# A change to a kernel

A Trainium2 kernel in Tile for eight cores. Each change is traced through the code before it is run; then its result is given, and at the end why.

## The inputs

From the reference program:

~~~python
kernel_name = 'mk_xattn_ffn_d1_seqx_r8_9e0a65'
~~~

The reference program's inputs, by name, type and shape, before any split over the cores:

~~~text
x: bfloat16 [32, 56, 256]
ctx_1024: bfloat16 [32, 1500, 128]
L0_xattn_Wq: bfloat16 [256, 256]
L0_xattn_bq: bfloat16 [256]
L0_xattn_Wk: bfloat16 [128, 256]
L0_xattn_bk: bfloat16 [256]
L0_xattn_Wv: bfloat16 [128, 256]
L0_xattn_bv: bfloat16 [256]
L0_xattn_Wkv_dca: bfloat16 [128, 512]
L0_xattn_bkv_dca: bfloat16 [512]
L0_xattn_qn_w: bfloat16 [16]
L0_xattn_qn_b: bfloat16 [16]
L0_xattn_kn_w: bfloat16 [16]
L0_xattn_kn_b: bfloat16 [16]
L0_xattn_kn_dca_w: bfloat16 [16]
L0_xattn_kn_dca_b: bfloat16 [16]
L0_xattn_Wo: bfloat16 [256, 256]
L0_xattn_bo: bfloat16 [256]
L0_ffn_Wr: bfloat16 [256, 32]
L0_ffn_Wg: bfloat16 [32, 256, 176]
L0_ffn_Wu: bfloat16 [32, 256, 176]
L0_ffn_Wd: bfloat16 [32, 176, 256]
L0_ffn_Wsg: bfloat16 [256, 704]
L0_ffn_Wsu: bfloat16 [256, 704]
L0_ffn_Wsd: bfloat16 [704, 256]
L0_ffn_Wse: bfloat16 [256, 1]
~~~

## The kernel

This version passes the check below. Parts that the changes do not touch are left out, as marked.

~~~python
import numpy as np
import contextlib
import ml_dtypes
import concourse.bass as bass
from concourse import mybir
BF = mybir.dt.bfloat16
F32 = mybir.dt.float32
AF = mybir.ActivationFunctionType
ALU = mybir.AluOpType
AX = mybir.AxisListType
ALL8 = ("core_a", "core_b", "hbm")
G8 = [list(range(8))]
# ... lines 13 to 18 left out
def bc(ap, axis, n):
    sh = list(ap.shape)
    sh[axis] = n
    return ap.broadcast_to(sh)
# ... lines 23 to 37 left out
    for hf in range(2):
# ... lines 39 to 48 left out
    for hf in range(2):
# ... lines 50 to 64 left out
def kernel(tc, ins, outs):
    nc = tc.nc
    V, S, T, P = nc.vector, nc.scalar, nc.tensor, nc.gpsimd
    ET = mybir.EngineType
    W = {k.replace("L0_xattn_", "").replace("L0_ffn_", ""): v for k, v in ins.items()}
# ... lines 70 to 75 left out
    with contextlib.ExitStack() as es:
        cp = es.enter_context(tc.tile_pool(name="cp", bufs=1))
        wp = es.enter_context(tc.tile_pool(name="wp", bufs=2))
        ps_s = es.enter_context(tc.tile_pool(name="ps_s", bufs=2, space=bass.MemoryType.PSUM))
        ps_z = es.enter_context(tc.tile_pool(name="ps_z", bufs=1, space=bass.MemoryType.PSUM))
# ... lines 81 to 83 left out
        def wps(shape, dt=F32):
            return ps_w.tile(shape, dt, tag="w", name="w")
        def bps_(shape, dt=F32):
            return ps_b.tile(shape, dt, tag="b", name="b")
# ... lines 88 to 114 left out
        warm = cp.tile([128, 512], BF, name="warm")
        V.memset(warm[:], 0.0)
        V.memset(xt[32:64], 0.0)
        V.memset(xt[96:128], 0.0)
        eps6 = cp.tile([128, 1], F32, name="eps6")
# ... lines 120 to 125 stand in the diff
        V.memset(eighth[:], 0.125)
        V.memset(yT[:, :, 1488:1536], 0.0)
        V.memset(yd[:], 0.0)
        Vball = cp.tile([128, 2, 12, 16, 32], BF, name="Vball")
        Vb = [Vball[:, i] for i in range(2)]
# ... lines 131 to 133 left out
        P.dma_start(out=Wcat[:, 0, :], in_=W["Wk"][:, :])
        P.dma_start(out=Wcat[:, 1, :], in_=W["Wv"][:, :])
        for a in range(2):
            nc.scalar.dma_start(out=xt[64 * a : 64 * a + 56], in_=xj[bass.ds(pid_a, 1), a].rearrange("o t i c -> (o t) i c"))
        def load_y(j):
            src = ctx[bass.ds(pid_s + 8 * j, 1), :, :].rearrange("a t c -> (a t) c")
            nc.sync.dma_start_transpose(out=yT[:, j, 0:1408], in_=src[0:1408, :])
            nc.sync.dma_start_transpose(out=yT[:, j, 1408:1488], in_=src[1404:1484, :])
        load_y(0)
        S.preload_act_table_set("natural_log_exp_and_others")
        for hf, nm in ((0, "bk"), (1, "bv")):
            b2 = W[nm][:].rearrange("(h two d) -> two h d", two=2, d=16)
            P.dma_start(out=braw[:, hf : hf + 1], in_=b2[0].unsqueeze(2))
        P.dma_start(out=C[:, 0:nfirst], in_=cst_d[:, 0:nfirst])
        P.dma_start(out=Wq_t[:], in_=W["Wq"][:, :].rearrange("(k p) n -> p k n", p=128))
        P.dma_start(out=rows[:, 0, :], in_=W["bq"][:].unsqueeze(0))
        vecs = ("qn_w", "qn_b", "kn_w", "kn_dca_w")
        for i in range(4):
            nc.sync.dma_start(out=nvec[:, i : i + 1], in_=bc(W[vecs[i]][:].unsqueeze(0).unsqueeze(2), 0, 8))
        load_y(1)
        pid_v = nc.vector.partition_id()
        def warmup(n):
            wt = ps_b.tile([128, 512], F32, tag="b", name="b")
            for _ in range(n):
                mm(wt[:], warm[:, 0:128], warm[:], True, True)
        warmup(9)
        def late_loads_1():
# ... lines 161 to 163 left out
            nc.sync.dma_start(out=rows[:, 2, :], in_=W["bkv_dca"][0:256].unsqueeze(0))
        def late_loads_2():
            load_y(2)
            nc.sync.dma_start(out=rows[:, 1, :], in_=W["bo"][:].unsqueeze(0))
            nc.sync.dma_start(out=Wo_t[:], in_=W["Wo"][:, :].rearrange("(k p) n -> p k n", p=128))
            for hf, nm in ((0, "bk"), (1, "bv")):
                b2 = W[nm][:].rearrange("(h two d) -> two h d", two=2, d=16)
                nc.sync.dma_start(out=braw[:, 4 + hf : 5 + hf], in_=b2[1].unsqueeze(2))
            bd = W["bkv_dca"][:].rearrange("(k p) -> p k", p=128)
            nc.sync.dma_start(out=braw[:, 6:8], in_=bd[:, 2:4])
        def late_loads_3():
            load_y(3)
            nc.sync.dma_start(out=C[:, nfirst:], in_=cst_d[:, nfirst:])
            nc.sync.dma_start(out=wl[:], in_=bc(wl_d[bass.ds(pid_s, 1), :], 0, 128))
# ... lines 178 to 192 left out
        def wk_prep(hf):
            h8 = slice(8 * hf, 8 * hf + 8)
            V.reduce_sum(wmean[:, h8], wc4[:, h8, 0, :], axis=AX.X)
            V.tensor_scalar(wmean[:, h8], wmean[:, h8], 1.0 / 16, None, op0=ALU.mult)
            V.tensor_tensor(WKm[:, h8], wc4[:, h8, 0, :], bc(wmean[:, h8].unsqueeze(2), 2, 16), ALU.subtract)
# ... lines 198 to 201 left out
        qmask = cp.tile([128, 4, 4], F32, name="qmask")
        st = cp.tile([128, 2, 6], F32, name="qst")
        mv = cp.tile([128, 2, 2], F32, name="qmv")
        rs = cp.tile([128, 2], F32, name="qrs")
        xln = cp.tile([128, 2, 256], BF, name="xln")
        xlT = cp.tile([128, 2, 2, 128], BF, name="xlT")
# ... lines 208 to 215 stand in the diff
            mm(bps[:], cc("cent"), braw[:, 0:2], True, True)
            V.tensor_copy(bT[:], bps[:])
        qn = cp.tile([128, 2, 16, 16], F32, name="qn")
        QB = [cp.tile([128, 2, 4, 4, 56], BF if m == 0 else F32, name="QB%d" % m) for m in range(2)]
        hmq = cp.tile([128, 2, 2, 16], F32, name="hmq")
        tqs = cp.tile([128, 2, 2, 2, 64], F32, name="tqs")
        nsq = cp.tile([128, 2, 2], F32, name="nsq")
        nmax = cp.tile([128, 1], F32, name="nmax")
        ffc = cp.tile([128, 1], F32, name="ffc")
        flag_i = cp.tile([1, 1], mybir.dt.int32, name="flag_i")
        def coefs():
# ... lines 227 to 237 stand in the diff
        def xl_transpose(J, alloc):
            tp = alloc([128, 2, 128], BF)
# ... lines 240 to 257 stand in the diff
            src = tqs[:, J, :, j0 % 2 : j0 % 2 + nj, 0:56]
            if eng is S:
# ... lines 260 to 281 stand in the diff
            kst[j] = dict(
                kc=wp.tile([128, 2, 1536], BF, tag="kc", name="kc"),
                sq=wp.tile([128, 2, 1536], BF, tag="sq", name="sq", bufs=1),
            )
        def k_unit(j, c, hf, evac, sqeng, kp=None, nt=4):
            if kp is None:
                kp = wps([128, 512])[:]
            k_mm(j, c, hf, kp, nt)
            k_post(j, c, hf, evac, sqeng, kp)
        def k_mm(j, c, hf, kp, nt=1):
# ... lines 292 to 295 left out
        def k_post(j, c, hf, evac, sqeng, kp):
            d = kst[j]
            cs = slice(512 * c, 512 * c + 512)
            kc, sq = d["kc"], d["sq"]
            if evac == "v":
                V.tensor_scalar(kc[:, hf, cs], kp, bT[:, hf : hf + 1], None, op0=ALU.add)
            else:
                S.activation(kc[:, hf, cs], kp, AF.Identity, bias=bT[:, hf : hf + 1])
            if sqeng == "p":
                P.tensor_tensor(sq[:, hf, cs], kc[:, hf, cs], kc[:, hf, cs], ALU.mult)
            elif sqeng == "v":
                V.tensor_tensor(sq[:, hf, cs], kc[:, hf, cs], kc[:, hf, cs], ALU.mult)
            else:
                S.activation(sq[:, hf, cs], kp, AF.Square, bias=bT[:, hf : hf + 1])
        def k_var(j, chunks, alloc=wps):
            d = kst[j]
            o_ = cols["blkv"][0]
            vp = alloc([128, 512])
            d["vp"] = vp
            for hf in range(2):
                for n_, c in enumerate(chunks):
                    mm(vp[32 * n_ : 32 * n_ + 32, :], C[:, o_ + 32 * hf : o_ + 32 * hf + 32], d["sq"][:, hf, 512 * c : 512 * c + 512], hf == 0, hf == 1)
        def k_rstd(j, chunks):
# ... lines 319 to 323 left out
            S.activation(lnv[0:r], d["vp"][0:r], AF.Ln, bias=eps6[0:r, :])
            S.activation(rstd[0:r], lnv[0:r], AF.Exp, scale=-0.5)
        def k_rep(j, chunks):
            d = kst[j]
            d["rep"] = wp.tile([128, 2, 1536], BF, tag="rep", name="rep", bufs=1)
            for n_, c in enumerate(chunks):
                for hf in range(2):
                    src = d["rstd"][32 * n_ + 8 * hf : 32 * n_ + 8 * hf + 8, :]
                    nc.sync.dma_start(out=d["rep"][:, hf, 512 * c : 512 * c + 512], in_=bc(src.unsqueeze(1), 1, 16))
        def kn_alloc(j):
            kst[j]["kn"] = wp.tile([128, 2, 1536], BF, tag="kn", name="kn")
        def k_mul(j, c, hf, eng):
# ... lines 336 to 339 left out
            eng.tensor_tensor(d["kn"][:, hf, cs], d["kc"][:, hf, cs], d["rep"][:, hf, cs], ALU.mult)
        def v_unit(j, u, eng="v", nt=4):
            vb = Vb[j % 2]
            t = 2 * u
            vp = wps([128, 2, 256])
# ... lines 345 to 349 left out
            if t < 10:
                if eng == "v":
                    V.tensor_copy(vb[:, t : t + 2, :, 0:16], vv)
                else:
                    S.activation(vb[:, t : t + 2, :, 0:16], vv, AF.Copy)
            else:
                V.tensor_copy(vb[:, t, :, 0:16], vv[:, 0])
                V.tensor_scalar(vb[:, t + 1, :, 0:16], vv[:, 1], csc[:, 1:2], None, op0=ALU.mult)
        def vinit(i, lo, hi):
            P.memset(Vb[i][:, lo:hi, :, 16:32], 1.0)
        def vinit_last(i):
            P.tensor_copy(Vb[i][:, 11, :, 16:32], bc(bc(csc[:, 1:2].unsqueeze(2), 1, 16), 2, 16))
        stile, ptile, ztile = {}, {}, {}
        def qk(j, t, shift=None):
            s = sps([128, 2, 512])
            stile[j, t] = s
            if shift:
                for rg in range(2):
                    mm(s[:, rg, 0:448], shift[0], shift[1 + rg], True, False)
            kn = kst[j]["kn"]
            for hf in range(2):
                for rg in range(2):
                    r = slice(64 * rg, 64 * rg + 64)
                    mm(s[:, rg, 224 * hf : 224 * hf + 224], kn[r, hf, 128 * t : 128 * t + 128], QB[0][r, hf, j].rearrange("p a b -> p (a b)"), not shift, True)
# ... lines 374 to 380 stand in the diff
                ztile[j] = ps_z.tile([128, 4, 56], F32, tag="z", name="z")
            z = ztile[j]
            for i in range(4):
                rg, hf = i // 2, i % 2
                for g in range(4):
                    mm(z[32 * g : 32 * g + 32, i, :], vb[:, t, hf * 8 + rg * 4 + g, :], p[:, rg, 224 * hf + 56 * g : 224 * hf + 56 * g + 56], t == 0 and i == 0, t == 11)
        vd = cp.tile([128, 16, 32], F32, name="vd")
        kd = cp.tile([128, 16, 16], F32, name="kd")
        hmd = cp.tile([128, 2, 16], F32, name="hmd")
        ydT = cp.tile([128, 128], BF, name="ydT")
        kdT = cp.tile([128, 2, 128], F32, name="kdT")
        pd = cp.tile([128, 2, 448], F32, name="pd")
        def dca_prep():
            yp_ = bps_([128, 128], BF)
            T.transpose(yp_[:], yd[:], ident)
            V.tensor_copy(ydT[:], yp_[:])
            P.memset(vd[:, :, 16:32], 1.0)
            yield
            kv = bps_([128, 2, 256])
# ... lines 400 to 417 stand in the diff
                    mm(sd[32 * j : 32 * j + 32, 224 * hf : 224 * hf + 224], kdT[r, hf, 32 * j : 32 * j + 32], QB[1][r, hf, j].rearrange("p a b -> p (a b)"), True, True)
            return sd
        def dca_pv(z, j):
            r = slice(32 * j, 32 * j + 16)
            for i in range(4):
                rg, hf = i // 2, i % 2
                for g in range(4):
                    mm(z[32 * g : 32 * g + 32, i, :], vd[r, hf * 8 + rg * 4 + g, :], pd[r, rg, 224 * hf + 56 * g : 224 * hf + 56 * g + 56], True, True)
# ... lines 426 to 428 left out
        def startup():
            k_alloc(0)
            kp = [wps([128, 512]) for _ in range(2)]
# ... lines 432 to 434 left out
            V.bn_aggr(mv[:, 0], st[:, 0])
            P.tensor_copy(identf[:], ident)
            S.activation(rs[:, 0:1], mv[:, 0, 1:2], AF.Ln, bias=eps5[:])
            S.activation(rs[:, 0:1], rs[:, 0:1], AF.Exp, scale=-0.5)
            V.tensor_scalar(xln[:, 0, :], xt[:, 0, :], mv[:, 0, 0:1], rs[:, 0:1], op0=ALU.subtract, op1=ALU.mult)
            k_mm(0, 0, 0, kp[0][:])
            k_mm(0, 0, 1, kp[1][:])
            warmup(3)
            bps = ps_z.tile([128, 2], F32, tag="z", name="z")
            bias_cols(bps)
            xl_transpose(0, bps_)
# ... lines 446 to 452 stand in the diff
            k_var(0, (0,), lambda sh: ps_z.tile(sh, F32, tag="z", name="z"))
            k_post(0, 1, 0, "a", "p", kp2[:, 0, :])
            k_post(0, 1, 1, "a", "p", kp2[:, 1, :])
            kp3 = [wps([128, 512]) for _ in range(2)]
            for hf in range(2):
                k_mm(0, 2, hf, kp3[hf][:])
            warmup(3)
            next(q0)
            k_rstd(0, (0,))
            q_coefs()
            next(q0)
# ... lines 464 to 467 left out
            for hf in range(2):
                mm(rp[:, hf, :], C[0:32, o_ + 128 * hf : o_ + 128 * hf + 128], kst[0]["rstd"][0:32, :], True, True)
            for h4 in range(4):
                build_q(0, 0, 1, h4, V if h4 < 2 else S)
            for hf in range(2):
# ... lines 473 to 478 stand in the diff
            V.tensor_copy(csc[:], C[:, cols["scol"][0] : cols["scol"][0] + 3])
            vinit_last(0)
            for h4 in range(4):
                build_q(0, 1, 1, h4, P)
            P.memset(zs[:, :, :, 56:64], 1.0)
            P.memset(zs[:, :, :, 120:128], 1.0)
# ... lines 485 to 488 left out
        def chain(*gs):
            for g in gs:
                yield from g
        def q1_steps():
            V.tensor_scalar(xln[:, 1, :], xt[:, 1, :], mv[:, 1, 0:1], rs[:, 1:2], op0=ALU.subtract, op1=ALU.mult)
            yield
# ... lines 495 to 507 stand in the diff
                T.transpose(zt[:, i].rearrange("p a b -> p (a b)"), zsrc[:, i, :], identf[:])
            rd = wp.tile([128, 4, 4], F32, tag="rd", name="rd")
            V.reciprocal(rd[:], zt[:, :, :, 16])
            V.tensor_tensor(
                dst.rearrange("p (hf rg g d) -> p rg hf g d", hf=2, rg=2, g=4),
                zt[:, :, :, 0:16].rearrange("p (rg hf) g d -> p rg hf g d", rg=2),
                bc(rd[:].rearrange("p (rg hf) g -> p rg hf g", rg=2).unsqueeze(4), 4, 16),
# ... lines 515 to 524 stand in the diff
            for a in range(2):
                zd = bps_([128, 4, 56])
                dca_pv(zd, 2 * J + a)
                V.tensor_copy(zs[:, 1, :, 64 * a : 64 * a + 56], zd[:])
                yield
            normalise(zs[:, 1], cxd[:, J, :], bps_)
            yield
        def bias_steps():
            bvf = cp.tile([128, 2], F32, name="bvf")
            V.tensor_tensor(bvf[:], braw[:, 4:6], braw[:, 6:8], ALU.add)
            bvs = cp.tile([128, 2, 2], BF, name="bvs")
            V.tensor_copy(bvs[:, 0, :], bvf[:])
            V.tensor_tensor(bvs[:, 1, :], bvf[:], bvs[:, 0, :], ALU.subtract)
            yield
            bops = bps_([128, 256])
            for i in range(2):
                for k in range(2):
                    T.matmul(bops[:], bc(bvs[:, i, k : k + 1], 1, 128), Wo_t[:, k, :], start=(k == 0 and i == 0), stop=False)
            T.matmul(bops[:], onesr[0:1, :], rows[:, 1, :], start=False, stop=True)
            V.tensor_tensor(xBf[:], bc(bops[:].unsqueeze(1), 1, 2), xt[:], ALU.add)
            yield
        def wlo_steps():
            V.tensor_copy(wlf[:], wl[:])
            for r in range(8):
                V.scalar_tensor_tensor(wlo[:, r, :], cc("same"), wlf[:, r : r + 1], cc("cross"), op0=ALU.mult, op1=ALU.add)
                if r % 2:
                    yield
# ... lines 552 to 556 left out
        sgate = cp.tile([128, 2], F32, name="sgate")
# ... lines 558 to 566 left out
        am = cp.tile([88, 2, 128], BF, name="am")
# ... lines 568 to 574 left out
        def post(J, alloc):
            cf = wp.tile([128, 256], F32, tag="cf", name="cf", bufs=1)
            normalise(zs[:, 0], cf[:], alloc)
            V.tensor_tensor(cf[:], cf[:], cxd[:, J, :], ALU.add)
            cs_ = wp.tile([128, 2, 256], BF, tag="cs", name="cs", bufs=1)
            V.tensor_copy(cs_[:, 0], cf[:])
            V.tensor_tensor(cs_[:, 1], cf[:], cs_[:, 0], ALU.subtract)
            yield
            yield
            ct = alloc([128, 4, 128], BF)
            for k in range(4):
                T.transpose(ct[:, k, :], cs_[:, k // 2, 128 * (k % 2) : 128 * (k % 2) + 128], ident)
            cT = wp.tile([128, 4, 128], BF, tag="cT", name="cT", bufs=1)
            V.tensor_copy(cT[:], ct[:])
            yield
            ap_ = alloc([128, 256])
            for k in range(4):
                T.matmul(ap_[:], cT[:, k, :], Wo_t[:, k % 2, :], start=(k == 0), stop=(k == 3))
            V.tensor_tensor(x1[:, J, :], ap_[:], xBf[:, J, :], ALU.add)
            st2 = wp.tile([128, 6], F32, tag="st2", name="st2")
            mv2 = wp.tile([128, 2], F32, tag="mv2", name="mv2")
            V.bn_stats(st2[:], x1[:, J, :])
# ... lines 597 to 604 stand in the diff
            ht = alloc([128, 2, 128], BF)
            for k in range(2):
                T.transpose(ht[:, k, :], hb[:, J, 128 * k : 128 * k + 128], ident)
            V.tensor_copy(hTall[:, J], ht[:])
            V.tensor_tensor(hl[:], hf32[:], hb[:, J, 0:256], ALU.subtract)
            yield
        def gate(lcol, J, scale):
            e1 = wp.tile([128, 1], F32, tag="e1", name="e1")
            V.tensor_scalar(e1[:], lcol, -80.0, None, op0=ALU.max)
            S.activation(e1[:], e1[:], AF.Exp, scale=-1.0)
            V.tensor_scalar(e1[:], e1[:], 1.0, 1.0 / scale, op0=ALU.add, op1=ALU.mult)
            V.reciprocal(sgate[:, J : J + 1], e1[:])
        def choose(J, alloc):
            ht = alloc([128, 2, 128], BF)
            for k in range(2):
                T.transpose(ht[:, k, :], hl[:, 128 * k : 128 * k + 128], ident)
            V.tensor_copy(hlT[:], ht[:])
            yield
            lp = alloc([128, 33])
            for k in range(2):
                T.matmul(lp[:], hTall[:, J, k, :], Wr_t[:, k, :], start=(k == 0), stop=False)
            for k in range(2):
                T.matmul(lp[:], hlT[:, k, :], Wr_t[:, k, :], start=False, stop=(k == 1))
            lg = wp.tile([128, 33], F32, tag="lg", name="lg")
            V.tensor_copy(lg[:], lp[:])
            m8 = wp.tile([128, 8], F32, tag="m8", name="m8")
            V.max(m8[:], lg[:, 0:32])
            V.tensor_scalar(hb[:, J, 256:288], lg[:, 0:32], m8[:, 3:4], csc[:, 2:3], op0=ALU.is_ge, op1=ALU.mult)
            with tc.collective(replica_groups=G8, shared_outs=[ev[:]], sems=1) as cl:
                (rsem,) = cl.sems
                cl.remote_dma_broadcast_einops(ev[:], hb[:, J, :], remote_sem=rsem, repeat="R p f -> S p R f")
                cl.wait_inc(rsem, 16, acquire=[ev[:]])
            yield
            nm = wp.tile([128, 2], F32, tag="nm", name="nm")
            V.tensor_scalar(nm[:, 0:1], m8[:, 0:1], -1.0, None, op0=ALU.mult)
            e_ = wp.tile([128, 32], F32, tag="e_", name="e_")
            S.activation(e_[:], lg[:, 0:32], AF.Exp, bias=nm[:, 0:1])
            if J == 0:
                gate(lg[:, 32:33], 0, 0.5)
            yield
            V.tensor_tensor(e_[:], e_[:], hb[:, J, 256:288], ALU.mult)
            V.reduce_sum(nm[:, 1:2], e_[:], axis=AX.X)
            V.tensor_scalar(nm[:, 1:2], nm[:, 1:2], 0.5, None, op0=ALU.max)
            V.reciprocal(nm[:, 1:2], nm[:, 1:2])
            V.tensor_scalar(wfull[:], e_[:], nm[:, 1:2], None, op0=ALU.mult)
            yield
        def route(J, alloc):
# ... lines 652 to 657 left out
            V.tensor_scalar(ng[:], mo[:, 0:8, :], -4096.0, 4096.0, op0=ALU.mult, op1=ALU.add)
            yield
            pp = alloc([128, 8, 4])
            mm(pp[:], cc("tri"), mo[:, 0:8, :], True, False)
            for r in range(8):
                mm(pp[:, 0 : r + 1, :], cc("cross"), bc(mo[:, r : r + 1, :], 1, r + 1), False, r == 7 and J == 0)
                if r < 7:
                    mm(pp[:, r + 1 : 8, :], cc("samecross"), bc(mo[:, r : r + 1, :], 1, 7 - r), False, False)
            if J:
                mm(pp[:], cc("onesv"), bc(mo[:, 8:9, :], 1, 8), False, True)
            V.tensor_tensor(ng[:], ng[:], pp[:], ALU.add)
            sel = wp.tile([128, 32, 32], BF, tag="sel", name="sel", bufs=1)
            V.tensor_tensor(sel[:], bc(ng[:].rearrange("p a b -> p (a b)").unsqueeze(2), 2, 32), bc(cc("iota").unsqueeze(1), 1, 32), ALU.is_equal)
            yield
            pt = alloc([32, 2, 128])
# ... lines 673 to 680 left out
            for k in range(2):
                xp = alloc([128, 128])
# ... lines 683 to 686 left out
            if J == 0:
                bt = wp.tile([128, 32], F32, tag="bt", name="bt")
                V.reduce_sum(bt[:], mk.rearrange("p r e -> p e r"), axis=AX.X)
                V.tensor_copy(base[:], bt[:])
                cn = alloc([128, 32])
                mm(cn[:], cc("onesv"), base[:], True, True)
                mn = wp.tile([1, 1], F32, tag="mn", name="mn")
                V.tensor_reduce(mn[:], cn[0:1, :], axis=AX.X, op=ALU.min)
# ... lines 695 to 708 stand in the diff
            for q in range(2):
                wb = alloc([128, 4, 128])
                for k in range(4):
                    mm(wb[:, k, :], exm[:, 128 * (4 * q + k) : 128 * (4 * q + k) + 128], pw[:, 1, :], True, True)
                wbs = wp.tile([128, 4, 128], F32, tag="wbs", name="wbs", bufs=1)
                S.activation(wbs[:].rearrange("p a b -> p (a b)"), wb[:].rearrange("p a b -> p (a b)"), AF.Copy)
                yield
                pb = alloc([128, 4, 128])
                for k in range(4):
                    mm(pb[:, k, :], exm[:, 128 * (4 * q + k) : 128 * (4 * q + k) + 128], pw[:, 0, :], True, True)
                V.scalar_tensor_tensor(CT[:, 4 * q : 4 * q + 4, :], pb[:], csc[:, 0:1], wbs[:], op0=ALU.is_equal, op1=ALU.mult)
                yield
        def experts(J, alloc):
            gu = alloc([88, 2, 2, 128])
            for f in range(2):
                for i, w_ in enumerate((Wg, Wu)):
# ... lines 725 to 731 stand in the diff
                for e in range(4):
                    mm(yp[32 * e : 32 * e + 32, :], am[:, f, 32 * e : 32 * e + 32], Wd[:, e, f, :], f == 0, f == 1)
            V.tensor_scalar(ye[:], yp[:], 0.5, None, op0=ALU.mult)
            with tc.collective(replica_groups=G8, shared_outs=[yall[:]], sems=1) as cl:
                (rsem,) = cl.sems
                cl.remote_dma_broadcast_einops(yall[:], ye[:], remote_sem=rsem, repeat="R p f -> S p R f")
                cl.wait_inc(rsem, 16, acquire=[yall[:]])
            yield
        def combine(J, alloc):
            cpz = alloc([128, 256])
            for k in range(8):
                T.matmul(cpz[:], CT[:, k, :], yall[:, k, :], start=(k == 0), stop=(k == 7))
            V.tensor_tensor(x1[:, J, :], cpz[:], x1[:, J, :], ALU.add)
            yield
        def shared_mm(J, f0, nf, gu):
            for i, w_ in enumerate((Wsg, Wsu)):
# ... lines 748 to 755 stand in the diff
                T.matmul(sp[:], act[:, J, f, :], Wsd[:, f, :], start=(f == 0), stop=(f == 7))
            V.scalar_tensor_tensor(fin[:, J, :], sp[:], sgate[:, J : J + 1], x1[:, J, :], op0=ALU.mult, op1=ALU.add)
        oj = out[:, :, :].rearrange("(i a r) t c -> a i t r c", r=8, a=2)
        def put_out(J):
            with tc.collective(replica_groups=G8, shared_outs=[fall[:, J]], sems=1) as cl:
                (rsem,) = cl.sems
                cl.remote_dma_broadcast_einops(fall[:, J], fin[:, J, :], remote_sem=rsem, repeat="R p f -> S p R f")
                cl.wait_inc(rsem, 16, acquire=[fall[:, J]])
            for a in range(2):
                nc.sync.dma_start(out=oj[a, J], in_=fall[64 * a : 64 * a + 56, J])
        def shared_steps(J, alloc):
# ... lines 767 to 776 stand in the diff
                input_ln(J)
                xl_transpose(J, bps_)
                for _ in q_path(J, bps_):
                    pass
                for m in range(2):
                    for h4 in range(4):
                        build_q(m, 2 * J, 2, h4, V)
# ... lines 784 to 787 left out
            def col_max(src, nj):
                tm = bps_([112, 4, 128])
                for c in range(4):
                    T.transpose(tm[:, c, :], src[:, 112 * c : 112 * c + 112], identf[:])
                if nj == 1:
                    V.reduce_max(m_[0:112, :, 0], tm[:], axis=AX.X)
                else:
                    V.reduce_max(m_[0:112], tm[:].rearrange("p c (j k) -> p c j k", j=4)[:, :, :, 0:16], axis=AX.X)
            def diag_neg(rg, j):
                for c in range(4):
# ... lines 798 to 804 stand in the diff
                sh = wps([128, 448])
                for j in range(4):
                    mm(sh[32 * j : 32 * j + 32, :], ones_b[0:112, 0:32], diag_neg(j % 2, j), True, True)
                V.tensor_tensor(mx[:], mx[:], sh[:], ALU.add)
                S.activation(pd[:, rg, :], mx[:], AF.Exp)
            for J in range(2):
                for _ in dca_out(J):
                    pass
            for j in range(4):
                k_alloc(j)
                for c in range(3):
                    for hf in range(2):
                        k_unit(j, c, hf, "v", "v", nt=1)
                k_var(j, (0, 1, 2))
                k_rstd(j, (0, 1, 2))
                k_rep(j, (0, 1, 2))
                for c in range(3):
                    for hf in range(2):
                        k_mul(j, c, hf, V)
                for u in range(6):
                    v_unit(j, u, nt=1)
                mx2 = [scr(), scr()]
                for t in range(12):
                    qk(j, t)
                    for rg in range(2):
                        if t == 0:
                            V.tensor_copy(mx2[rg][:], stile[j, t][:, rg, 0:448])
                        else:
                            V.tensor_tensor(mx2[rg][:], mx2[rg][:], stile[j, t][:, rg, 0:448], ALU.max)
                dms = []
                for rg in range(2):
                    col_max(mx2[rg], 1)
                    dms.append(diag_neg(rg, 0))
# ... lines 838 to 843 left out
                    yield j // 2
        def run(*gs):
            for g in gs:
                for _ in g:
                    pass
# ... lines 849 to 888 stand in the diff
            if i + 1 < 48:
                qk(*tiles[i + 1])
            if t == 0 and j:
                pv(j - 1, 11)
                take_z(j - 1)
            elif t == 2:
                pv(j, 0)
                pv(j, 1)
            elif t > 2:
# ... lines 898 to 929 stand in the diff
        rare = nc.values_load(flag3[0:1, 0:1], engines=every, min_val=0, max_val=1)
        with tc.If(rare > 0):
            unsafe = nc.values_load(flag_i[0:1, 0:1], engines=every, min_val=0, max_val=1)
            with tc.If(unsafe > 0):
                for J in slow_attention():
                    run(post(J, wps))
                    if J == 0:
                        run(choose(0, wps), route(0, wps), cmat(wps), experts(0, wps), combine(0, wps))
                    else:
# ... lines 939 to 948 stand in the diff
            with tc.If(more > 0):
                run(choose(1, wps), route(1, wps), cmat(wps), experts(1, wps), combine(1, wps))
                shared_down(1, wps)
                put_out(1)
~~~

## The check

Each version is built for the chip and then run in the instruction-level simulator with its race detector on. The run must end, and the outputs must be finite and agree with the reference within bounds. A version can fail by a data race, a semaphore race, a deadlock, NaN or inf, wrong values, a read of memory that it has not written, or a refusal by the build. The simulator fills memory that was never written with NaN and refuses most reads of bytes that still belong to an earlier tile. Tile gives a tile its slot at its first write; tiles of one tag take their slots in the order in which the code first writes them, while other ready work may be reordered; a deadlock over slots is found when the kernel is built. The race detector takes semaphore waits and drains, with what follows from them, as order. Queue order serves between TensorE's matmuls and transposes, except in the row-tile case below; on another engine it does not order a compute instruction's write after an earlier compute instruction's read, whatever the distance. It also counts as data races, when nothing orders them, two engines on one PSUM bank and 32-partition quadrant, reads included; two matmuls from different row tiles of one tiling mode into one bank and quadrant; and two Pool instructions in which different Q7 cores both read or both write the same 16 partitions, the cores being counted from each operand's start partition. A wait on an engine's compute instruction covers its earlier compute instructions. Most reads of SBUF or PSUM bytes last written under another tensor's name are refused, padding included.

## Change 1, to the kernel above

~~~diff
--- before.py
+++ after.py
@@ -120,6 +120,8 @@
         V.memset(eps6[:], 1e-6)
         eps5 = cp.tile([128, 1], F32, name="eps5")
         V.memset(eps5[:], 1e-5)
+        mhalf = cp.tile([128, 1], F32, name="mhalf")
+        V.memset(mhalf[:], -0.5)
         onesr = cp.tile([1, 128], BF, name="onesr")
         V.memset(onesr[:], 1.0)
         eighth = cp.tile([128, 128], F32, name="eighth")
@@ -208,8 +210,8 @@
         def input_ln(i, norm=True):
             V.bn_stats(st[:, i], xt[:, i, :])
             V.bn_aggr(mv[:, i], st[:, i])
-            S.activation(rs[:, i : i + 1], mv[:, i, 1:2], AF.Ln, bias=eps5[:])
-            S.activation(rs[:, i : i + 1], rs[:, i : i + 1], AF.Exp, scale=-0.5)
+            P.tensor_scalar(rs[:, i : i + 1], mv[:, i, 1:2], 1e-5, None, op0=ALU.add)
+            P.tensor_tensor(rs[:, i : i + 1], rs[:, i : i + 1], mhalf[:], ALU.pow)
             if norm:
                 V.tensor_scalar(xln[:, i, :], xt[:, i, :], mv[:, i, 0:1], rs[:, i : i + 1], op0=ALU.subtract, op1=ALU.mult)
         def bias_cols(bps):
@@ -227,11 +229,13 @@
             V.scalar_tensor_tensor(nsq[:], qab[:], 16.0 / BOUND_SQ, qab[:], op0=ALU.mult, op1=ALU.mult)
             for _ in range(2):
                 V.tensor_tensor(nsq[:, 0], nsq[:, 0], nsq[:, 0], ALU.mult)
+        def coefs_max():
             nps = bps_([128, 4])
             mm(nps[:], eighth[:], nsq[:].rearrange("p a b -> p (a b)"), True, True)
             V.reduce_max(nmax[:], nps[:], axis=AX.X)
             V.tensor_scalar(ffc[:], nmax[:], 1.0, None, op0=ALU.is_lt)
             V.tensor_scalar(flag_i[:], nmax[0:1], 1.0, None, op0=ALU.is_ge)
+            V.tensor_scalar(qmask[:], qmask[:], ffc[:, 0:1], None, op0=ALU.mult)
         def q_coefs():
             V.scalar_tensor_tensor(qab[:], bc(nvec[:, 0:2].unsqueeze(2), 2, 2), 0.25, bc(nvec[:, 2:4].unsqueeze(1), 1, 2), op0=ALU.mult, op1=ALU.mult)
             V.tensor_tensor(qmask[:], bc(qab[:].rearrange("p i m -> p (i m)").unsqueeze(2), 2, 4), bc(cc("m4").unsqueeze(1), 1, 4), ALU.mult)
@@ -240,18 +244,24 @@
             for k in range(2):
                 T.transpose(tp[:, k, :], xln[:, J, 128 * k : 128 * k + 128], ident)
             V.tensor_copy(xlT[:, J], tp[:])
-        def head_ln_1(dst, src, mm_, n):
+        def head_ln_1(dst, src, mm_, n, fast):
             V.reduce_sum(mm_[:, 0], src, axis=AX.X)
-            V.tensor_scalar(mm_[:, 0], mm_[:, 0], 1.0 / 16, None, op0=ALU.mult)
-            V.tensor_tensor(dst, src, bc(mm_[:, 0].unsqueeze(2), 2, 16), ALU.subtract)
+            V.scalar_tensor_tensor(dst, bc(mm_[:, 0].unsqueeze(2), 2, 16), -1.0 / 16, src, op0=ALU.mult, op1=ALU.add)
             sq = wp.tile([128, n, 16], F32, tag="hsq", name="hsq", bufs=1)
-            S.activation(sq[:], dst, AF.Square)
+            if fast:
+                S.activation(sq[:], dst, AF.Square)
+            else:
+                P.tensor_tensor(sq[:], dst, dst, ALU.mult)
             return sq
-        def head_ln_2(dst, mm_, sq):
+        def head_ln_2(dst, mm_, sq, fast):
             vv = mm_[:, 1]
             V.reduce_sum(vv, sq[:], axis=AX.X)
+            if not fast:
+                yield
             S.activation(vv, vv, AF.Ln, bias=eps6[:], scale=1.0 / 16)
             S.activation(vv, vv, AF.Exp, scale=-0.5)
+            if not fast:
+                yield
             V.tensor_tensor(dst, dst, bc(vv.unsqueeze(2), 2, 16), ALU.mult)
         def build_q(m, j0, nj, h4, eng):
             J = j0 // 2
@@ -260,22 +270,24 @@
                 S.activation(QB[m][:, :, j0 : j0 + nj, h4, :], src, AF.Identity, bias=qmask[:, 2 + m, h4 : h4 + 1], scale=qmask[:, m, h4 : h4 + 1])
                 return
             eng.tensor_scalar(QB[m][:, :, j0 : j0 + nj, h4, :], src, qmask[:, m, h4 : h4 + 1], qmask[:, 2 + m, h4 : h4 + 1], op0=ALU.mult, op1=ALU.add)
-        def q_path(J, alloc):
+        def q_path(J, alloc, fast=False):
             qps = alloc([128, 16, 16])
             q2 = qps[:].rearrange("p a b -> p (a b)")
             for k in range(2):
                 mm(q2, xlT[:, J, k, :], Wq_t[:, k, :], k == 0, False)
             mm(q2, onesr[0:1, :], rows[:, 0, :], False, True)
-            sq = head_ln_1(qn[:, J], qps[:], hmq[:, J], 16)
-            yield
-            head_ln_2(qn[:, J], hmq[:, J], sq)
-            yield
-            if J:
-                yield
+            sq = head_ln_1(qn[:, J], qps[:], hmq[:, J], 16, fast)
+            yield
+            yield from head_ln_2(qn[:, J], hmq[:, J], sq, fast)
+            yield
             tq = alloc([128, 2, 128])
             for k in range(2):
                 T.transpose(tq[:, k, :], qn[:, J, 8 * k : 8 * k + 8, :].rearrange("p a b -> p (a b)"), identf[:])
-            S.activation(tqs[:, J].rearrange("p k a t -> p k (a t)"), tq[:], AF.Copy)
+            dst = tqs[:, J].rearrange("p k a t -> p k (a t)")
+            if fast:
+                S.activation(dst, tq[:], AF.Copy)
+            else:
+                V.tensor_copy(dst, tq[:])
             yield
         kst = {}
         def k_alloc(j):
@@ -374,7 +386,7 @@
         def ex(j, t, guard=True):
             p = wp.tile([128, 2, 448], BF, tag="p", name="p", bufs=4)
             ptile[j, t] = p
-            S.activation(p[:], stile[j, t][:, :, 0:448], AF.Exp, scale=ffc[:, 0:1] if guard else 1.0)
+            S.activation(p[:], stile[j, t][:, :, 0:448], AF.Exp, scale=ffc[:, 0:1] if guard and j == 0 else 1.0)
         def pv(j, t):
             vb, p = Vb[j % 2], ptile[j, t]
             if t == 0:
@@ -400,18 +412,17 @@
             mm(kv[:], ydT[:], Wcat[:, 2:4, :], True, False)
             mm(kv[:, 0, :], onesr[0:1, 0:128], rows[:, 2, :], False, True)
             V.tensor_copy(vd[:, :, 0:16], kv[:, 1, :].rearrange("p (h d) -> p h d", d=16))
-            sq_ = head_ln_1(kd[:], kv[:, 0, :].rearrange("p (h d) -> p h d", d=16), hmd, 16)
-            yield
-            head_ln_2(kd[:], hmd, sq_)
-            yield
+            sq_ = head_ln_1(kd[:], kv[:, 0, :].rearrange("p (h d) -> p h d", d=16), hmd, 16, False)
+            yield
+            yield from head_ln_2(kd[:], hmd, sq_, False)
             yield
             kt = bps_([128, 2, 128])
             for k in range(2):
                 T.transpose(kt[:, k, :], kd[:, 8 * k : 8 * k + 8, :].rearrange("p a b -> p (a b)"), identf[:])
             V.tensor_copy(kdT[:], kt[:])
             yield
-        def dca_qk(rg):
-            sd = bps_([128, 448])
+        def dca_qk(rg, alloc):
+            sd = alloc([128, 448])
             r = slice(64 * rg, 64 * rg + 64)
             for j in range(4):
                 for hf in range(2):
@@ -446,7 +457,7 @@
             k_post(0, 0, 0, "a", "a", kp[0][:])
             kp2 = sps([128, 2, 512])
             k_mm(0, 1, 0, kp2[:, 0, :])
-            q0 = q_path(0, bps_)
+            q0 = q_path(0, bps_, True)
             k_post(0, 0, 1, "v", "v", kp[1][:])
             next(q0)
             k_mm(0, 1, 1, kp2[:, 1, :])
@@ -473,6 +484,7 @@
                 V.tensor_tensor(kst[0]["kn"][:, hf, 0:512], kst[0]["kc"][:, hf, 0:512], rp[:, hf, :], ALU.mult)
             k_post(0, 2, 0, "a", "p", kp3[0][:])
             qk(0, 0)
+            coefs_max()
             k_post(0, 2, 1, "v", "v", kp3[1][:])
             P.tensor_copy(WVm[:], wc4[:, :, 1, :])
             vinit(0, 4, 11)
@@ -495,13 +507,11 @@
             xl_transpose(1, bps_)
             yield
             yield from q_path(1, bps_)
-            for h4 in range(4):
-                build_q(0, 2, 2, h4, P)
-            for h4 in range(4):
-                build_q(1, 0, 2, h4, P)
-            for h4 in range(4):
-                build_q(1, 2, 2, h4, P)
-            yield
+            for m, j0 in ((0, 2), (1, 0), (1, 2)):
+                for h4 in range(4):
+                    build_q(m, j0, 2, h4, P)
+                    if h4 % 2:
+                        yield
         def normalise(zsrc, dst, alloc):
             zt = alloc([128, 4, 4, 32])
             for i in range(4):
@@ -515,10 +525,13 @@
                 ALU.mult,
             )
         def dca_rest():
-            for rg in range(2):
-                sd = dca_qk(rg)
-                S.activation(pd[:, rg, :], sd[:], AF.Exp, scale=ffc[:, 0:1])
-                yield
+            sd0 = dca_qk(0, bps_)
+            yield
+            S.activation(pd[:, 0, :], sd0[:], AF.Exp)
+            sd1 = dca_qk(1, wps)
+            yield
+            S.activation(pd[:, 1, :], sd1[:], AF.Exp)
+            yield
             for J in range(2):
                 yield from dca_out(J)
         def dca_out(J):
@@ -597,8 +610,8 @@
             V.bn_aggr(mv2[:], st2[:])
             yield
             r2 = wp.tile([128, 1], F32, tag="r2", name="r2")
-            S.activation(r2[:], mv2[:, 1:2], AF.Ln, bias=eps5[:])
-            S.activation(r2[:], r2[:], AF.Exp, scale=-0.5)
+            P.tensor_scalar(r2[:], mv2[:, 1:2], 1e-5, None, op0=ALU.add)
+            P.tensor_tensor(r2[:], r2[:], mhalf[:], ALU.pow)
             V.tensor_scalar(hb[:, J, 0:256], x1[:, J, :], mv2[:, 0:1], r2[:, 0:1], op0=ALU.subtract, op1=ALU.mult)
             V.tensor_scalar(hf32[:], x1[:, J, :], mv2[:, 0:1], r2[:, 0:1], op0=ALU.subtract, op1=ALU.mult)
             yield
@@ -695,14 +708,11 @@
                 V.tensor_scalar(flag2[:], mn[:], 32.0, None, op0=ALU.is_lt)
                 V.tensor_tensor(flag3[:], flag2[:], flag_i[:], ALU.max)
                 yield
-        def glu(dst, gp, up, silu):
+        def glu(dst, gp, up):
             n = gp.shape[-1]
             th = wp.tile([88, 512], F32, tag="th", name="th", bufs=2)
-            if silu:
-                S.activation(th[:, 0:n], gp, AF.Silu)
-            else:
-                S.activation(th[:, 0:n], gp, AF.Tanh, scale=0.5)
-                V.scalar_tensor_tensor(th[:, 0:n], th[:, 0:n], 1.0, gp, op0=ALU.add, op1=ALU.mult)
+            S.activation(th[:, 0:n], gp, AF.Tanh, scale=0.5)
+            V.scalar_tensor_tensor(th[:, 0:n], th[:, 0:n], 1.0, gp, op0=ALU.add, op1=ALU.mult)
             V.tensor_tensor(dst, th[:, 0:n], up, ALU.mult)
         def cmat(alloc):
             exm = cc("expand", 32)
@@ -725,7 +735,7 @@
                     for e in range(4):
                         for k in range(2):
                             mm(gu[:, i, f, 32 * e : 32 * e + 32], w_[:, e, k, 88 * f : 88 * f + 88], xeT[:, k, 32 * e : 32 * e + 32], k == 0 and e == 0 and i == 0 and f == 0, k == 1)
-            glu(am[:].rearrange("p a b -> p (a b)"), gu[:, 0].rearrange("p a b -> p (a b)"), gu[:, 1].rearrange("p a b -> p (a b)"), False)
+            glu(am[:].rearrange("p a b -> p (a b)"), gu[:, 0].rearrange("p a b -> p (a b)"), gu[:, 1].rearrange("p a b -> p (a b)"))
             yield
             yp = alloc([128, 256])
             for f in range(2):
@@ -748,8 +758,8 @@
                 for f in range(nf):
                     for k in range(2):
                         mm(gu[0:88, i, 128 * f : 128 * f + 128], w_[:, k, 88 * (f0 + f) : 88 * (f0 + f) + 88], hTall[:, J, k, :], k == 0 and f == 0 and (i == 0 or nf == 4), k == 1)
-        def shared_glu(J, f0, nf, gu, silu):
-            glu(act[:, J, f0 : f0 + nf, :].rearrange("p a b -> p (a b)"), gu[0:88, 0, 0 : 128 * nf], gu[0:88, 1, 0 : 128 * nf], silu)
+        def shared_glu(J, f0, nf, gu):
+            glu(act[:, J, f0 : f0 + nf, :].rearrange("p a b -> p (a b)"), gu[0:88, 0, 0 : 128 * nf], gu[0:88, 1, 0 : 128 * nf])
         def shared_down(J, alloc):
             sp = alloc([128, 256])
             for f in range(8):
@@ -767,10 +777,11 @@
             for f0 in range(0, 8, 2):
                 gu = alloc([88, 2, 256])
                 shared_mm(J, f0, 2, gu)
-                shared_glu(J, f0, 2, gu, False)
+                shared_glu(J, f0, 2, gu)
                 yield
         def slow_attention():
             kst.clear()
+            q_coefs()
             ones_b = cp.tile([128, 128], BF, name="ones_b")
             P.memset(ones_b[:], 1.0)
             for J in range(2):
@@ -798,7 +809,7 @@
                     V.tensor_scalar(dm[0:112, rg, c, :], ident[0:112, 0:112], m_[0:112, c, j : j + 1], -1.0, op0=ALU.mult, op1=ALU.mult)
                 return dm[0:112, rg].rearrange("p a b -> p (a b)")
             for rg in range(2):
-                sd = dca_qk(rg)
+                sd = dca_qk(rg, bps_)
                 mx = scr()
                 V.tensor_copy(mx[:], sd[:])
                 col_max(mx, 4)
@@ -849,40 +860,45 @@
         sched = {}
         def at(i, f, *a):
             sched.setdefault(i, []).append((f, a))
+        units = [(c, hf) for c in range(3) for hf in range(2)]
         at(0, v_unit, 0, 0)
-        at(0, input_ln, 1, False)
         at(0, k_var, 0, (1, 2))
-        at(0, k_rstd, 0, (1, 2))
-        at(0, k_rep, 0, (1, 2))
+        at(1, k_rstd, 0, (1, 2))
+        at(1, k_rep, 0, (1, 2))
         at(1, late_loads_1)
         at(1, v_unit, 0, 1)
         for u in range(4):
             at(2 + 2 * (u // 2), k_mul, 0, 1 + u // 2, u % 2, V)
-        for u, i in ((2, 2), (3, 5), (4, 7), (5, 9)):
+        for u, i in ((2, 4), (3, 6), (4, 8), (5, 10)):
             at(i, v_unit, 0, u)
         at(2, vinit, 1, 0, 11)
         at(2, vinit_last, 1)
-        units = [(c, hf) for c in range(3) for hf in range(2)]
+        at(2, input_ln, 1, False)
+        at(1, k_alloc, 1)
+        for (c, hf), i in zip(units, (1, 2, 3, 3, 5, 6)):
+            at(i, k_unit, 1, c, hf, "v", "p")
         for j in range(1, 4):
             b0 = 12 * (j - 1)
-            at(0 if j == 1 else b0 - 6, k_alloc, j)
+            if j > 1:
+                at(b0 - 5, k_alloc, j)
             for u, (c, hf) in enumerate(units):
-                at(u if j == 1 else b0 - 6 + 2 * u, k_unit, j, c, hf, "vvavva"[u], "p" if j > 1 else "pvpvpv"[u])
-                at(b0 + 9 + 2 * u, v_unit, j, u)
-                at(b0 + 10 + c, k_mul, j, c, hf, P if (c, hf) in ((1, 1), (2, 1)) else V)
-            b1_ = b0 + 6
-            at(b1_, k_var, j, (0, 1, 2))
-            at(b1_ + 1, k_rstd, j, (0, 1, 2))
-            at(b1_ + 1, k_rep, j, (0, 1, 2))
+                if j > 1:
+                    at(b0 - 5 + 2 * u, k_unit, j, c, hf, "v", "p")
+                at(b0 + 12 + 2 * u, v_unit, j, u)
+                at(b0 + 10 + c, k_mul, j, c, hf, V)
+            at(b0 + 7, k_var, j, (0, 1, 2))
+            at(b0 + 8, k_rstd, j, (0, 1, 2))
+            at(b0 + 8, k_rep, j, (0, 1, 2))
         at(2, late_loads_2)
         at(5, late_loads_3)
         at(9, late_loads_4)
-        at(32, lambda: S.preload_act_table_set("exp_and_others"))
+        at(33, lambda: S.preload_act_table_set("exp_and_others"))
         def idle(n):
             for _ in range(n):
                 yield
         b1 = chain(q1_steps(), dca_prep(), bias_steps(), wlo_steps(), dca_rest())
-        b2 = chain(post(0, bps_), choose(0, bps_), shared_steps(0, bps_), route(0, bps_), cmat(bps_), experts(0, bps_), idle(3), combine(0, bps_))
+        b2 = chain(post(0, bps_), choose(0, bps_), route(0, bps_), cmat(bps_), experts(0, bps_), idle(3), combine(0, bps_))
+        b3 = shared_steps(0, wps)
         tiles = [(j, t) for j in range(4) for t in range(12)]
         for i, (j, t) in enumerate(tiles):
             ex(j, t)
@@ -898,32 +914,31 @@
                 pv(j, t - 1)
             for f, a in sched.get(i, []):
                 f(*a)
-            if i >= 2 and next(b1, "end") == "end" and i >= 26:
+            if i >= 3 and next(b1, "end") == "end" and i >= 26:
                 next(b2, None)
+            if i >= 34 and i % 2:
+                next(b3, None)
         pv(3, 11)
         for _ in b1:
             pass
-        S.preload_act_table_set("natural_log_exp_and_others")
         take_z(3)
         c1 = post(1, wps)
         for _ in c1:
             next(b2, None)
-        for _ in b2:
-            pass
+        run(b2, b3)
         shared_down(0, bps_)
         put_out(0)
         lps = wps([128, 1])
         for k in range(2):
             mm(lps[:], hTall[:, 1, k, :], Wr_t[:, k, 32:33], k == 0, k == 1)
-        gate(lps[:], 1, 1.0)
-        S.preload_act_table_set("silu_and_others")
+        gate(lps[:], 1, 0.5)
         gus = []
         for q in range(2):
             gu = sps([128, 2, 512])
             shared_mm(1, 4 * q, 4, gu)
             gus.append(gu)
         for q in range(2):
-            shared_glu(1, 4 * q, 4, gus[q], True)
+            shared_glu(1, 4 * q, 4, gus[q])
         shared_down(1, wps)
         put_out(1)
         every = [ET.PE, ET.Activation, ET.DVE, ET.Pool, ET.SP]
@@ -939,10 +954,8 @@
                         lps = wps([128, 1])
                         for k in range(2):
                             mm(lps[:], hTall[:, 1, k, :], Wr_t[:, k, 32:33], k == 0, k == 1)
-                        gate(lps[:], 1, 1.0)
+                        gate(lps[:], 1, 0.5)
                     run(shared_steps(J, wps))
-                    if J == 1:
-                        V.tensor_scalar(sgate[:, 1:2], sgate[:, 1:2], 0.5, None, op0=ALU.mult)
                     shared_down(J, wps)
                     put_out(J)
             more = nc.values_load(flag2[0:1, 0:1], engines=every, min_val=0, max_val=1)
~~~

### Trace

1. The diff, in order.
   - `mhalf` [128,1] F32 is added in `cp` and memset to -0.5.
   - `input_ln`: `rs` now comes from two Pool instructions.
   - `coefs` is split; the new `coefs_max` also scales `qmask` by `ffc`.
   - `head_ln_1`, `head_ln_2` and `q_path` take `fast`; `head_ln_2` becomes a generator.
   - `ex` applies the guard scale only for j == 0.
   - `dca_prep` uses the generator; `dca_qk` takes an allocator; `coefs_max()` runs after `qk(0, 0)`.
   - `q1_steps` yields inside its `build_q` loops; `dca_rest` is restructured over tags "b" and "w".
   - `post`: `r2` through Pool pow. `glu`: always Tanh, so the final scale becomes 0.5.
   - The schedule moves k, v and LN units; `b1` starts at i >= 3; `shared_steps` leaves `b2` for `b3`, stepped at odd i >= 34.
   - The tail and the slow path follow these changes.

2. `P.tensor_tensor(rs..., rs..., mhalf[:], ALU.pow)`: all operands are SBUF F32 [128,1], starting at partition 0. Each Q7 core therefore touches only its own 16 partitions, and no PSUM operand reaches Pool. `mhalf` is written by its memset before use. The Trainium skill does not say whether Pool takes `pow`; nothing printed contradicts it.

3. `head_ln_1`: `V.scalar_tensor_tensor(dst, bc(mm_...), -1/16, src, mult, add)` gives src - sum/16, the former value. `src` is PSUM (`qps` or `kv`) and `mm_` is SBUF. The Trainium skill's PSUM page allows one PSUM tensor input on VectorE, so this is legal. In the non-fast branch Pool squares SBUF `dst`.

4. Does `q0` still receive the right number of `next` calls? With `fast=True`, `head_ln_2` yields nothing, so `q_path` yields after LN1, after LN2 and after the transpose: three, as it did for J=0 before.

5. Does scaling `qmask` keep both flag cases right? `build_q(0,0,1,...)` precedes `coefs_max`, so QB[0] j=0 is unscaled and `ex` scales by `ffc` there. Every later `build_q` uses the scaled mask, both multiplier and bias, so scores are already zero when unsafe. `pd` then needs no scale. `slow_attention` calls `q_coefs()` to restore the mask. `nsq` for `coefs_max` comes from `coefs`, whose call lies in lines left out.

6. k schedule. Units for j=1 run at i = 1,2,3,3,5,6, `k_var` at 7, `k_rstd` and `k_rep` at 8, `k_mul` at 10,11,12. `qk(1,0)` runs at i=11 and needs c=0 (10). For j=2, `k_alloc` and the first unit run at 7, appended after `k_var(1)`; so the single `sq` slot is read before its new writer. For j=3 the same holds at 19. `kc` has two slots: j=0's last read is at 4, before j=2's write at 7. These orders close.

7. v schedule. `v_unit(1,u)` is at 12+2u; `pv(1,2u)` comes no earlier than iteration 13+2u (14 for u=0). For j=0, u=2 at 4 precedes `pv(0,4)` at 5 and u=5 at 10 precedes `pv(0,10)` at 11. For j=3, u=5 at 46 precedes `pv(3,10)` at 47. `Vb` reuse at 24 and 36 follows the previous reads at 12 and 24.

8. Does `b1` end early enough for `b2`? Its yields are counted from the new code.
   - `q1_steps`: 1 after `xln`, 1 after `xl_transpose`, 5 in `q_path` (LN1; two in `head_ln_2`; one; transpose), 6 in the builds (three pairs, two yields each) = 13.
   - `dca_prep`: 1, then LN1 1, `head_ln_2` 2, 1, `kdT` 1 = 6.
   - `bias_steps`: 2. `wlo_steps`: at r = 1,3,5,7 = 4 printed.
   - `dca_rest`: 3, then `dca_out` twice with 3 each = 9.
   - Sum: 34. Any yield in the left-out lines after `wlo_steps` could only add.

9. The old count for comparison: 7 + 5 + 2 + 4 + 8 = 26, started at i=2, so the steps filled i=2..27 and "end" came at i=28. Now the first `next(b1)` is at i=3, the 34th at i=36, and "end" first appears at i=37. The test `next(b1, "end") == "end" and i >= 26` advances `b2` only then. So `post(0)` starts at i=37, nine iterations later than before.

10. What does `b3` need? `if i >= 34 and i % 2: next(b3, None)` fires first at i=35. It runs `shared_mm(0, 0, 2, gu)`, whose matmul has moving operand `hTall[:, J, k, :]` with J=0. The only printed writer of `hTall[:, 0]` is `V.tensor_copy(hTall[:, J], ht[:])` in `post`, after five yields. It therefore runs on the sixth `next(b2)`, at i=42.

11. Could another line order that? Formerly `shared_steps(0, bps_)` stood in one chain after `post(0, bps_)` and `choose(0, bps_)`, so program order gave writer before reader. As a separate generator it has only the iteration number. Tile's dependencies follow traced order: the reads at i=35, 37, 39 and 41 are traced before the write at i=42, which becomes a later write after a read. No semaphore makes the reader wait for data not yet traced. All four `shared_mm` calls (f0 = 0,2,4,6) precede the write. No printed line initialises `hTall`.

12. Second consequence of the lateness. At i=36 `take_z(j - 1)` evacuates ztile[2]. The body of `take_z` is left out, but `post` reads `zs[:, 0]` for both J, and the printed indexing gives `zs` only attention row 0 and dca row 1. At i=37 `post(0)` would normalise a half already replaced by j=2, giving finite but wrong values.

13. `dca_rest`: `sd0` lies in tag "b" and `sd1` in tag "w", each 448 × 4 = 1792 bytes, inside one bank. Their `Exp` readers depend on no later tile of either tag, so later first writes can wait on them without a cycle. `glu` with Tanh leaves 2·silu, and `gate(..., 0.5)` halves it on both J, matching the removed multiply.

14. Weighing. The pow legality is unstated. The `zs` overwrite is a value fault that would appear only in the final comparison. The read of `hTall[:, 0]` at i=35 is met earlier, holds on every schedule because the traced order itself places it before any writer, and touches bytes nobody has written. The forecast is a refusal for reading unwritten memory.

Verdict before the run: it reads memory that it has not written, or goes out of bounds (chance of passing: 6 in 100).

### Result

The version read memory that it had not written, or went out of bounds.

~~~text
concourse.bass_interp.WorkerFailure: Worker process crashed during simulation: 1 (exit code 1), 2 (exit code 1), 3 (exit code 1), 4 (exit code 1), 5 (exit code 1), 6 (exit code 1), 7 (exit code 1), 8 (exit code 1)
Worker 1 raised RuntimeError: Attempt to read data for sbuf tensor hTall_332 (id: 74) accessed memory that's uninitialized
(The other workers' errors are in this exception's `raised`, and on stderr.)
~~~

## Trying a fix

Steps 8 to 11 found it: worker 1's uninitialized sbuf tensor `hTall_332` (id 74) is `hTall[:, 0]`, read by `b3` at i=35 before `post(0)` writes it at i=42. Stepping `b1` twice from i=20 also mends step 12: "end" falls at i=28 again, before `take_z(2)`.

~~~diff
--- before.py
+++ after.py
@@ -915,4 +915,6 @@
             for f, a in sched.get(i, []):
                 f(*a)
+            if i >= 20:
+                next(b1, None)
             if i >= 3 and next(b1, "end") == "end" and i >= 26:
                 next(b2, None)
~~~

By i=19 `b1` has had 17 calls; nine iterations of two make 35, so `post(0)` starts at i=28. It reads `zs` before i=36 and writes `hTall[:, 0]` at i=33, before `b3` reads at i=35. Left-out yields could delay it: up to four still fit. No tile is added. Pairs of `dca_rest` steps keep their program order. The remaining risk is a value fault or race that the early stop hid. Chance of passing: 80 in 100.

The patched version passed the check.

The run confirms that writing `hTall[:, 0]` before the first `b3` step clears the refusal; the patched version was not run on a chip. The patch cures the fault by traced order: the read now follows its writer, so Tile makes it wait for the write, and no wait is written by hand. It gives up part of the wider spacing of `b1`: from i=20 two steps share an iteration. The mend of step 12 rests on the left-out body of `take_z` and no run tested it alone. The start of `b3` is still tied to `b2` by iteration number alone.

## Why change 1 failed

The rule comes from the code and Tile's model: dependencies follow traced order, so Tile adds no wait that ties a read to a writer traced later. In the kernel before the change, `shared_steps` stood behind `post` and `choose` in one chain, which forced the order. A chip would be harmed too: `act[:, 0]` would be built from leftover bytes, and the printed main path does not recompute it before `shared_down(0, bps_)`.

The trace in hindsight. The verdict before the run was right, for the right cause. Steps 8 to 11 decided it, and their numbers recount.

Step 12's `zs` overwrite rests on the left-out body of `take_z`, and no run followed it to an effect. By the printed counts the patched version normalises in `post(0)` at i=28, ahead of `take_z(2)` at i=36. The pass also settles, for build and simulator, step 2's doubt about `pow` on Pool. Step 8's count leaves out unprinted lines after `wlo_steps`, which could only add delay.

To carry over. When a generator is taken out of a chain and stepped by iteration number, count the yields ahead of its producer and check that the writing step is traced before the first reading step. Recount when other edits add yields to the chain in front.
